# A change to a kernel

A Trainium2 kernel in raw Bass. Each change is traced through the code before it is run; then its result is given, and at the end why.

## The inputs

From the reference program:

~~~python
kernel_name = 'mk_seq_preln_d1_jaxref_r8_72a439'
_drawn_inputs = setup_inputs
def setup_inputs(seed: int=0):
    np.random.seed(seed)
    _w = jnp.asarray
    def _L0_attn_setup():
        import jax, jax.numpy as jnp
        import numpy as np
        B, N, D = (4, 512, 128)
        H, F = (16, 128)
        HD = D // H
        key = jax.random.key(seed)
        k1, k2, k3, k4, k5 = jax.random.split(key, 5)
        x = jax.random.normal(k1, (B, N, D), dtype=jnp.float32)
        W_qkv = jax.random.normal(k2, (3 * D, D), dtype=jnp.float32) * np.sqrt(2.0 / D)
        proj = jax.random.normal(k3, (H, HD, F), dtype=jnp.float32) / np.sqrt(HD)
        W_out = jax.random.normal(k4, (D, D), dtype=jnp.float32) * np.sqrt(2.0 / D)
        b_out = jnp.zeros((D,), dtype=jnp.float32)
        return {'x': x, 'W_qkv': W_qkv, 'proj': proj, 'W_out': W_out, 'b_out': b_out}
    _L0_attn_in = _L0_attn_setup()
    def _L0_ffn_setup():
        import jax, jax.numpy as jnp
        import numpy as np
        EMBED_DIM = 128
        HIDDEN_DIM = 512
        NUM_EXPERTS = 8
        TOP_K = 2
        key = jax.random.key(seed)
        ks = jax.random.split(key, 4)
        std1 = float(np.sqrt(2.0 / EMBED_DIM))
        std2 = float(np.sqrt(2.0 / HIDDEN_DIM))
        x = jax.random.normal(ks[0], (1, 256, EMBED_DIM), dtype=jnp.float32)
        w_router = jax.random.normal(ks[1], (EMBED_DIM, NUM_EXPERTS), dtype=jnp.float32) * 0.02
        w1 = jax.random.normal(ks[2], (NUM_EXPERTS, EMBED_DIM, HIDDEN_DIM), dtype=jnp.float32) * std1
        b1 = jnp.zeros((NUM_EXPERTS, HIDDEN_DIM), dtype=jnp.float32)
        w2 = jax.random.normal(ks[3], (NUM_EXPERTS, HIDDEN_DIM, EMBED_DIM), dtype=jnp.float32) * std2
        b2 = jnp.zeros((NUM_EXPERTS, EMBED_DIM), dtype=jnp.float32)
        return {'x': x, 'w_router': w_router, 'w1': w1, 'b1': b1, 'w2': w2, 'b2': b2}
    _L0_ffn_in = _L0_ffn_setup()
    _d = {'L0_attn_x': _L0_attn_in['x'], 'L0_attn_W_qkv': _L0_attn_in['W_qkv'], 'L0_attn_proj': _L0_attn_in['proj'], 'L0_attn_W_out': _L0_attn_in['W_out'], 'L0_attn_b_out': _L0_attn_in['b_out'], 'L0_ffn_w_router': _L0_ffn_in['w_router'], 'L0_ffn_w1': _L0_ffn_in['w1'], 'L0_ffn_b1': _L0_ffn_in['b1'], 'L0_ffn_w2': _L0_ffn_in['w2'], 'L0_ffn_b2': _L0_ffn_in['b2']}
    _x0 = _d['L0_attn_x']
    _d['L0_attn_x'] = jax.random.normal(jax.random.fold_in(jax.random.key(seed), 1), (8, 256, 128), dtype=_x0.dtype)
    del _x0
    return _d
def setup_inputs(seed=0):
    import zlib
    import numpy as np
    out = dict(_drawn_inputs(seed))
    spreads = {'L0_attn_b_out': (0.0, 0.1), 'L0_ffn_b1': (0.0, 0.377), 'L0_ffn_b2': (0.0, 0.378)}
    factors = {}
    for name, (base, spread) in spreads.items():
        noise = np.random.default_rng([zlib.crc32(name.encode()), seed]).standard_normal(out[name].shape)
        drawn = base * np.exp(spread * noise) if base else spread * noise
        out[name] = jnp.asarray(drawn.astype(out[name].dtype))
    for name, factor in factors.items():
        out[name] = (out[name] * factor).astype(out[name].dtype)
    return out
~~~

## The kernel

This version passes the check below. Parts that the changes do not touch are left out, as marked.

~~~python
import math
from contextlib import ExitStack
import concourse.bass as bass
from concourse import mybir
F32 = mybir.dt.float32
F32R = mybir.dt.float32r
BF16 = mybir.dt.bfloat16
U32 = mybir.dt.uint32
I32 = mybir.dt.int32
ALU = mybir.AluOpType
ACT = mybir.ActivationFunctionType
AX = mybir.AxisListType
P = 128
D = 128
B, N = 8, 256
T = B * N // P
TPB = N // P
H, HD, F = 16, 8, 128
G = 4
HG = H // G
KS = 97
U = 16
RING = 4
FR = 8
SLOT = 16
CH = 4
TC = T // CH
E, HID = 8, 512
C = HID // P
EPS = 1e-5
WARM_UP = 3
CONSTS = 5
RT = 4
NR = T // RT
ROW = 130
BT = 256
CAP = T * P + BT
NB = 23
EARLY = 5
NSMALL = 4
NBIG = NB - NSMALL - EARLY
ER = 3
TRASH = E * CAP
XG_ROWS = TRASH + BT
FAR = 1 << 20
XS = 6
WS = 4
YS = 4
GS = 3
MS = 4
GT = 512
TG = GT // P
NG = T // TG
CV = dict(expert=(0, E), base=(E, 2 * E), thr=(2 * E, 3 * E), one=(3 * E, 4 * E), full=(4 * E, 5 * E),
          following=(5 * E, 6 * E), half=(6 * E, 7 * E), blk=(7 * E, 7 * E + NB), blkrow=(7 * E + NB, 7 * E + 2 * NB))
CV_COLS = 7 * E + 2 * NB
def build(nc, x, wqkvT, proj3, woT, bout, wr, wcat, b1, b2, ident, upper, cvec, dest, xg, y2, out):
    with ExitStack() as ctx:
        def sb(name, shape, dt=F32):
            return ctx.enter_context(nc.sbuf_tensor(name, shape, dt))
        def ps(name, shape):
            return ctx.enter_context(nc.psum_tensor(name, shape, F32))
        def sem(name):
            return ctx.enter_context(nc.semaphore(name))
# ... lines 65 to 80 left out
        fill = sb("fill", [P, 2, ROW])
        half_neg = sb("half_neg", [P, TC])
        warm = sb("warm", [P, 1])
        x_all = sb("x_all", [P, T, D])
        stats = sb("stats", [P, T, 6])
        mv = sb("mv", [P, T, 2])
# ... lines 87 to 91 left out
        stack = sb("stack", [P, 2, G, 2, N], F32R)
        exps = sb("exps", [P, RING, 512])
        feats = sb("feats", [P, FR, 512])
        kvT = sb("kvT", [P, 2 * F])
        kv_z = sb("kv_z", [F, H, 2 * SLOT])
        atT = sb("atT", [P, 2 * N])
        rden = sb("rden", [P, TPB * H])
        attn = sb("attn", [P, TPB, D])
        attnT = sb("attnT", [D, N])
        stats2 = sb("stats2", [P, TPB, 6])
        mv2 = sb("mv2", [P, TPB, 2])
        rstd2 = sb("rstd2", [P, TPB])
        xn2 = sb("xn2", [P, 2, 2, RT, ROW])
        xn2T = sb("xn2T", [D, 2, N])
        lmax = sb("lmax", [P, T])
        ls = sb("ls", [P, T, E])
        lexp = sb("lexp", [P, T, E])
        lsum = sb("lsum", [P, T])
        top8 = sb("top8", [P, T, 8])
        etop = sb("etop", [P, T, 2])
        topi = sb("topi", [P, T, 8], U32)
        topf = sb("topf", [P, T, 2])
        chosen = sb("chosen", [P, T, 2, E])
        mask = sb("mask", [P, T, E], BF16)
        run = sb("run", [P, NR, E], BF16)
        part = sb("part", [P, E])
        rank_s = sb("rank_s", [P, RT, E])
        prod = sb("prod", [P, RT, 2, E])
        posf = sb("posf", [P, T, 2])
        posu = sb("posu", [P, T, 2], U32)
        nblk = sb("nblk", [P, E])
        nfloor = sb("nfloor", [P, E])
        odd = sb("odd", [P, E])
        odd_upto = sb("odd_upto", [P, E])
        small = sb("small", [P, E])
        small_upto = sb("small_upto", [P, E])
        big = sb("big", [P, E + 1])
        small_row = sb("small_row", [P, E + 1])
        taken_upto = sb("taken_upto", [P, E + 1])
        taken = sb("taken", [P, E + 1])
        from_row = sb("from_row", [P, E])
        first_row = sb("first_row", [P, 1])
# ... lines 134 to 141 left out
        endi = sb("endi", [P, E], I32)
# ... lines 143 to 149 left out
        def of_spare(n):
            given[0] += n
            assert given[0] <= 4 * HID
            return spare[:, given[0] - n:given[0]]
# ... lines 154 to 158 left out
        over = of_spare(E * E).rearrange("p (e j) -> p e j", e=E)
# ... lines 160 to 181 left out
        def gel_of(ring, k, a):
            return ring[k % GS][:, a, :].rearrange("p (c n) -> p c n", c=2)[:, :, 0:halves(k) * P]
        def cvec_of(name):
            return cv[:, CV[name][0]:CV[name][1]]
# ... lines 186 to 194 left out
        count_ps = [x_ps[:, 2 * T * E + E * i:2 * T * E + E * (i + 1)] for i in range(2)]
# ... lines 196 to 239 left out
        x1_done = sem("x1_done")
        l2_stats = sem("l2_stats")
        l2_mv = sem("l2_mv")
        l2_veps = sem("l2_veps")
        l2_rstd = sem("l2_rstd")
# ... lines 245 to 249 left out
        wlo_done = sem("wlo_done")
# ... lines 251 to 265 left out
        count_mm = sem("count_mm")
        counted = sem("counted")
        bias_set = sem("bias_set")
        list_done = sem("list_done")
        ends_done = sem("ends_done")
        fill_set = sem("fill_set")
        filled = sem("filled")
# ... lines 273 to 293 left out
        def xnT_bank(c):
            return x_ps if c % 2 == 0 else kv_ps
        def halves(k):
            return 1 if k >= NB - NSMALL else 2
        def outs(k):
            return sum(halves(i) for i in range(k))
        def sent_upto(s, k):
            return 16 * sum(halves(i) for i in range(s, k, YS))
        def tiles_of(r):
            return r * RT, (r + 1) * RT
        block = ctx.enter_context(nc.Block())
        @block.sync
        def _(sp):
# ... lines 307 to 317 left out
            def stack_batch(b):
                k = b % 2
                for g in range(G):
                    there = stack_first[g] if b == 0 else stack_in[k]
                    rows = slice(32 * g, 32 * g + 32)
                    for at, src in ((0, hi_v), (32, lo_v), (64, hi_v)):
                        sp.dma_start(st_f[at:at + 32, k, g, :, :], src[rows, :, b, :]).then_inc(there, 16)
            sp.dma_start(woT_s[:], woT).then_inc(consts_in, 16)
            sp.dma_start(bout_s[:], bout).then_inc(consts_in, 16)
# ... lines 327 to 331 left out
            sp.dma_start(dest_s[:], dest).then_inc(route_in, 16)
            sp.wait_ge(fill_set, 1)
            sp.dma_start(xg[TRASH:TRASH + BT, :].rearrange("(p j) w -> p j w", j=2), fill[:]).then_inc(filled, 16)
            sp.wait_ge(hi_done, 1)
            sp.wait_ge(lo_done, 1)
            stack_batch(0)
            stack_batch(1)
            for b in range(2, B):
# ... lines 340 to 342 left out
                stack_batch(b)
                sp.wait_ge(wlo_done, 2 * (b - 1))
                sp.dma_start(w_raw[:, b % 2, :, :], wcat[b]).then_inc(w_in[b % 2], 16)
            sp.wait_ge(feat_mm, B * U)
            sp.wait_ge(list_done, 2)
            sp.wait_ge(wlo_done, 2 * E)
            sp.wait_ge(vz_done, 2 * B)
            def w1_of(k):
                s = k % WS
                if k >= WS:
                    sp.wait_ge(hid_mm, C * (k - WS + 1))
                    sp.wait_ge(gelu_done, C * (k - WS + 1))
                e = sp.value_load(ei[0:1, k:k + 1], min_val=0, max_val=E - 1)
                sp.dma_start(w1_slot_f[s], w1_f[:, bass.ds(e, 1), :, :]).then_inc(w1_in[s], 16)
            def rows_of(k):
                s = k % XS
                if k >= XS:
                    sp.wait_ge(xT_mm, k - XS + 1)
                    sp.wait_ge(tag_done, k - XS + 1)
                row = sp.value_load(rowi[0:1, k:k + 1], min_val=0, max_val=TRASH)
                sp.dma_start(xgs[:, s, 0:halves(k), :],
                             xg[bass.ds(row, halves(k) * P), :].rearrange("(j p) w -> p j w", p=P)
                             ).then_inc(xg_in[s], 16)
            for k in range(WS):
                w1_of(k)
            for r in range(ER):
                sp.wait_ge(sent[r], 32 * RT)
            for k in range(EARLY):
                rows_of(k)
            sp.wait_ge(ends_done, 1)
            for e in range(E):
                row = sp.value_load(endi[0:1, e:e + 1], min_val=0, max_val=TRASH)
                sp.dma_start(xg[bass.ds(row, BT), :].rearrange("(p j) w -> p j w", j=2), fill[:]).then_inc(filled, 16)
            w1_of(WS)
            sp.wait_ge(list_done, 4)
            for r in range(ER, NR):
                sp.wait_ge(sent[r], 32 * RT)
            sp.wait_ge(filled, 16 * (E + 1))
            rows_of(EARLY)
            for k in range(WS + 1, NB):
# ... lines 383 to 397 left out
        def _(pool):
            pool.memset(half_neg[:], -0.5).then_inc(pool_set, 1)
            pool.memset(fill[:], 0.0).then_inc(pool_set, 1)
            pool.wait_ge(pool_set, 2)
            pool.memset(proj_st[96:97, :].bitcast(F32), 1.0).then_inc(ones_set, 1)
            pool.wait_ge(ones_set, 1)
            pool.memset(fill[:].bitcast(U32)[:, :, D], FAR).then_inc(fill_set, 1)
            pool.wait_ge(fill_set, 1)
            for c in range(CH):
                ts = slice(c * TC, (c + 1) * TC)
                pool.wait_ge(ln_mv, TC * (c + 1))
                pool.tensor_scalar(rstd[:, ts], mv[:, ts, 1], EPS, None, ALU.add).then_inc(ln_veps, 1)
                pool.wait_ge(ln_veps, c + 1)
                pool.tensor_tensor(rstd[:, ts], rstd[:, ts], half_neg[:], ALU.pow).then_inc(ln_rstd, 1)
            pool.wait_ge(ln_rstd, CH)
            for k in range(2):
# ... lines 414 to 422 left out
            def v_z_of(b):
                pool.wait_ge(v_done, b // 2 + 1)
                if b >= 2:
                    pool.wait_ge(feat_used, b * U - (2 * U - 8))
                dst = v_z[:, b % 2, :, :, :].rearrange("p j (s l h) c -> p l (j s) h c", s=2, l=2)
                for l in range(2):
                    pool.tensor_copy(dst[:, l, :, :, SLOT * l:SLOT * l + HD], v_src[:, b, l]).then_inc(vz_done, 1)
            def rstd2_of(b):
                pool.wait_ge(l2_mv, 2 * b + 2)
                pool.tensor_scalar(rstd2[:], mv2[:, :, 1], EPS, None, ALU.add).then_inc(l2_veps, 1)
                pool.wait_ge(l2_veps, b + 1)
                pool.tensor_tensor(rstd2[:], rstd2[:], half_neg[:, 0:TPB], ALU.pow).then_inc(l2_rstd, 1)
            def dest_of(b):
                k, at = b // 2 % 2, TPB * (b % 2)
                if b >= 4:
                    pool.wait_ge(sent[b // 2 - 2], 32 * RT)
                for c in range(2):
                    pool.tensor_copy(xn2_u[:, k, c, at:at + TPB, D], dest_s[:, c, b * TPB:(b + 1) * TPB]).then_inc(dest_set, 1)
            def norm_of(b):
                rstd2_of(b)
                pool.wait_ge(l2_rstd, b + 1)
                k, at = b // 2 % 2, TPB * (b % 2)
                if b >= 4:
                    pool.wait_ge(xn2T_ps, b - 3)
                    pool.wait_ge(xn2_twice, b - 3)
                    pool.wait_ge(sent[b // 2 - 2], 32 * RT)
                for j in range(TPB):
                    t = b * TPB + j
                    pool.tensor_scalar(xn2[:, k, 0, at + j, 0:D], x_all[:, t, :], mv2[:, j, 0:1], rstd2[:, j:j + 1],
                                       ALU.subtract, ALU.mult).then_inc(l2_xn, 1)
                dest_of(b)
            def w_lo_of(e):
                pool.wait_ge(whi_done, 2 * e + 2)
                pool.tensor_tensor(w1[:, e, 1, :], w_raw[:, e % 2, 0, :], w1_f[:, e, 0, :],
                                   ALU.subtract).then_inc(wlo_done, 1)
                pool.tensor_tensor(w2[:, e, :, 1, :], w_raw[:, e % 2, 1, :].rearrange("p (c d) -> p c d", d=D),
                                   w2[:, e, :, 0, :].bitcast(F32), ALU.subtract).then_inc(wlo_done, 1)
            def send(r, c, lo=0, hi=RT):
                t0, t1 = tiles_of(r)
                pool.wait_ge(gates_done, r + 1)
                pool.wait_ge(pos_done, r + 1)
                pool.wait_ge(dest_set, 4 * (r + 1))
                if c:
                    pool.wait_ge(xn2_twice, 2 * (r + 1))
                else:
                    pool.wait_ge(l2_xn, t1)
                for t in range(t0 + lo, t0 + hi):
                    pool.indirect_dma_start(out=xg, out_offset=bass.IndirectOffsetOnAxis(posu[:, t, c:c + 1], 0),
                                            in_=xn2[:, r % 2, c, t - t0, :], in_offset=None, bounds_check=XG_ROWS - 1,
                                            oob_is_err=False).then_inc(sent[r], 16)
            v_z_of(0)
            for b in range(B):
# ... lines 475 to 486 left out
                if b == 5:
                    send(0, 0)
                    send(0, 1)
                if b == 6:
                    w_lo_of(5)
                    w_lo_of(6)
                    send(1, 0)
                if b == 7:
                    w_lo_of(7)
                    send(1, 1)
            rstd2_of(B - 2)
            dest_of(B - 2)
            send(NR - 2, 0)
            send(NR - 2, 1, 0, RT - 1)
            rstd2_of(B - 1)
            dest_of(B - 1)
            send(NR - 2, 1, RT - 1, RT)
            send(NR - 1, 0)
            send(NR - 1, 1)
            for k in range(NB):
                s = k % YS
                pool.wait_ge(tag_done, k + 1)
                for j in range(halves(k)):
                    pool.wait_ge(yout_done, outs(k) + j + 1)
                    pool.indirect_dma_start(out=y2, out_offset=bass.IndirectOffsetOnAxis(tag_u[:, k % MS, j, 0:1], 0),
                                            in_=y_out[s][:, j, :], in_offset=None, bounds_check=2 * T * P - 1,
                                            oob_is_err=False).then_inc(y_sent[s], 16)
        @block.vector
        def _(dve):
            def stats_of(c):
                for t in range(c * TC, (c + 1) * TC):
                    dve.bn_stats(stats[:, t, :], x_all[:, t, :]).then_inc(ln_stats, 1)
                dve.wait_ge(ln_stats, (c + 1) * TC)
                for t in range(c * TC, (c + 1) * TC):
                    dve.bn_aggr(mv[:, t, :], stats[:, t, :]).then_inc(ln_mv, 1)
            def norm_of(c):
                dve.wait_ge(ln_rstd, c + 1)
                if c >= 2:
                    dve.wait_ge(xnT_ps, c - 1)
                for j in range(TC):
                    t = c * TC + j
                    dve.tensor_scalar(xn[:, c % 2, j, :], x_all[:, t, :], mv[:, t, 0:1], rstd[:, t:t + 1],
                                      ALU.subtract, ALU.mult).then_inc(ln_xn, 1)
            def lo_of(c):
                dve.wait_ge(hi_done, c + 1)
                cs = slice(c * TC * P, (c + 1) * TC * P)
                dve.tensor_tensor(qk_lo[:, :, cs], feat_ps[:, 2 * (c % 2):2 * (c % 2) + 2, :],
                                  qk_hi[:, :, cs].bitcast(F32), ALU.subtract).then_inc(lo_done, 1)
# ... lines 535 to 554 left out
                              ALU.subtract).then_inc(proj_split, 1)
            lo_of(2)
            lo_of(3)
            dve.wait_ge(route_in, 3 * 16)
            dve.tensor_copy(upper_b[:], upper_s[:]).then_inc(ones_done, 1)
            by_head = mix_ps[:].rearrange("p (t c) -> p t c", c=SLOT)
            def l2_stats_of(b):
                dve.wait_ge(x1_done, b + 1)
                for j in range(TPB):
                    dve.bn_stats(stats2[:, j, :], x_all[:, b * TPB + j, :]).then_inc(l2_stats, 1)
            def l2_mv_of(b):
                dve.wait_ge(l2_stats, b * 2 + 2)
                for j in range(TPB):
                    dve.bn_aggr(mv2[:, j, :], stats2[:, j, :]).then_inc(l2_mv, 1)
            def den_of(b):
                dve.wait_ge(atok_ps, b + 1)
                dve.tensor_scalar(rden[:], by_head[:, :, HD], 1e-8, None, ALU.add).then_inc(den_done, 1)
            def rden_of(b):
                dve.wait_ge(den_done, b + 1)
                dve.reciprocal(rden[:], rden[:]).then_inc(rden_done, 1)
            def attn_of(b):
                dve.wait_ge(rden_done, b + 1)
                dve.tensor_tensor(attn[:].rearrange("p j (h d) -> p (j h) d", d=HD), by_head[:, :, 0:HD],
                                  rden[:].rearrange("p (t o) -> p t o", o=1).to_broadcast((P, TPB * H, HD)),
                                  ALU.mult).then_inc(attn_done, 1)
            def x1_of(b):
                dve.wait_ge(y_mm, b + 1)
                dve.tensor_tensor(x_b[:, b, :], mix_ps[:, 0:TPB * D], x_b[:, b, :], ALU.add).then_inc(x1_done, 1)
            steps = 0
            def link(ins):
                nonlocal steps
                steps += 1
                ins.then_inc(route, 1)
            def linked():
                dve.wait_ge(route, steps)
            def over_experts(a, n):
                return a.rearrange("p (t o) -> p t o", o=1).to_broadcast((P, n, E))
            def lmax_of(r):
                t0, t1 = tiles_of(r)
                dve.wait_ge(logit_mm, (r + 1) * RT // TPB)
                link(dve.tensor_reduce(lmax[:, t0:t1], logit_ps[:, t0:t1, :], AX.X, ALU.max))
            def shift_of(r):
                t0, t1 = tiles_of(r)
                linked()
                dve.tensor_tensor(ls[:, t0:t1, :], logit_ps[:, t0:t1, :], over_experts(lmax[:, t0:t1], RT),
                                  ALU.subtract).then_inc(shifted, 1)
            def top_of(r):
                t0, t1 = tiles_of(r)
                dve.wait_ge(shifted, r + 1)
                for t in range(t0, t1):
                    ins = dve.max(top8[:, t, :], ls[:, t, :])
                ins.then_inc(topped, 1)
            def top_index_of(r):
                t0, t1 = tiles_of(r)
                dve.wait_ge(topped, r + 1)
                for t in range(t0, t1):
                    ins = dve.max_index(topi[:, t, :], top8[:, t, :], ls[:, t, :])
                link(ins)
            def topf_of(r):
                t0, t1 = tiles_of(r)
                linked()
                link(dve.tensor_copy(topf[:, t0:t1, :], topi[:, t0:t1, 0:2]))
            def chosen_of(r):
                t0, t1 = tiles_of(r)
                linked()
                en = cvec_of("expert").rearrange("p (o e) -> p o e", o=1).to_broadcast((P, 2 * RT, E))
                tf = topf[:, t0:t1, :].rearrange("p t (c o) -> p (t c) o", o=1).to_broadcast((P, 2 * RT, E))
                link(dve.tensor_tensor(chosen[:, t0:t1].rearrange("p t c e -> p (t c) e"), en, tf, ALU.is_equal))
            def mask_of(r):
                t0, t1 = tiles_of(r)
                linked()
                dve.tensor_tensor(mask[:, t0:t1, :], chosen[:, t0:t1, 0, :], chosen[:, t0:t1, 1, :],
                                  ALU.add).then_inc(mask_done, 1)
            def run_of(r):
                t0, t1 = tiles_of(r)
                dve.wait_ge(mask_done, r + 1)
                by_e = mask[:, t0:t1, :].rearrange("p t e -> p e t")
                link(dve.tensor_reduce(part[:], by_e, AX.X, ALU.add))
                linked()
                if r == 0:
                    dve.tensor_copy(run[:, 0, :], part[:]).then_inc(run_done, 1)
                else:
                    dve.wait_ge(run_done, r)
                    dve.tensor_tensor(run[:, r, :], run[:, r - 1, :], part[:], ALU.add).then_inc(run_done, 1)
            def rank_of(r):
                t0, t1 = tiles_of(r)
                dve.wait_ge(rank_mm, r + 1)
                base = cvec_of("base").rearrange("p (o e) -> p o e", o=1).to_broadcast((P, RT, E))
                dve.tensor_tensor(rank_s[:], rank_ps[:, t0:t1, :], base, ALU.add).then_inc(rank_done, 1)
            def prod_of(r):
                t0, t1 = tiles_of(r)
                dve.wait_ge(rank_done, r + 1)
                rank = rank_s[:].rearrange("p t (o e) -> p t o e", o=1).to_broadcast((P, RT, 2, E))
                link(dve.tensor_tensor(prod[:], chosen[:, t0:t1], rank, ALU.mult))
            def pos_of(r):
                t0, t1 = tiles_of(r)
                linked()
                link(dve.tensor_reduce(posf[:, t0:t1, :], prod[:], AX.X, ALU.add))
            def posu_of(r):
                t0, t1 = tiles_of(r)
                linked()
                dve.tensor_copy(posu[:, t0:t1, :], posf[:, t0:t1, :]).then_inc(pos_done, 1)
            def lsum_of(r):
                t0, t1 = tiles_of(r)
                dve.wait_ge(lexp_done, 2 * r + 2)
                link(dve.tensor_reduce(lsum[:, t0:t1], lexp[:, t0:t1, :], AX.X, ALU.add))
            def rsum_of(r):
                t0, t1 = tiles_of(r)
                linked()
                link(dve.reciprocal(lsum[:, t0:t1], lsum[:, t0:t1]))
            def gates_of(r):
                t0, t1 = tiles_of(r)
                linked()
                if r >= 2:
                    dve.wait_ge(sent[r - 2], 32 * RT)
                rs = lsum[:, t0:t1].rearrange("p (t o) -> p t o", o=1).to_broadcast((P, RT, 2))
                dve.tensor_tensor(xn2[:, r % 2, :, :, D + 1].rearrange("p c t -> p t c"), etop[:, t0:t1, :], rs, ALU.mult).then_inc(gates_done, 1)
            def norm2_of(b):
                dve.wait_ge(l2_rstd, b + 1)
                k, at = b // 2 % 2, TPB * (b % 2)
                dve.wait_ge(xn2T_ps, b - 3)
                dve.wait_ge(xn2_twice, b - 3)
                dve.wait_ge(sent[b // 2 - 2], 32 * RT)
                for j in range(TPB):
                    t = b * TPB + j
                    dve.tensor_scalar(xn2[:, k, 0, at + j, 0:D], x_all[:, t, :], mv2[:, j, 0:1], rstd2[:, j:j + 1],
                                      ALU.subtract, ALU.mult).then_inc(l2_xn, 1)
            def stops(upto_e, n):
                return upto_e.rearrange("p (o e) -> p o e", o=1).to_broadcast((P, n, E))
            def numbers(n):
                return cvec_of("blk")[:, 0:n].rearrange("p (k o) -> p k o", o=1).to_broadcast((P, n, E))
            def compared(out, cnt, name, op):
                over_e = cnt.rearrange("p (e o) -> p e o", o=1).to_broadcast((P, E, E))
                steps_e = cvec_of(name).rearrange("p (o j) -> p o j", o=1).to_broadcast((P, E, E))
                return dve.tensor_tensor(out, over_e, steps_e, op)
            def early_blocks():
                n = EARLY
                dve.wait_ge(count_mm, 1)
                compared(over, count_ps[0], "full", ALU.is_ge).then_inc(counted, 1)
                dve.wait_ge(counted, 1)
                link(dve.tensor_reduce(nblk[:], over, AX.X, ALU.add))
                linked()
                link(dve.tensor_tensor_scan(upto[:], cvec_of("one"), nblk[:], 0.0, ALU.mult, ALU.add))
                linked()
                link(dve.tensor_tensor(past[:, 0:n, :], stops(upto[:], n), numbers(n), ALU.is_le))
                link(dve.scalar_tensor_tensor(out=from_row[:], in0=upto[:], scalar=-float(BT),
                                              in1=cvec_of("following"), op0=ALU.mult, op1=ALU.add))
                linked()
                link(dve.tensor_reduce(eblk[:, 0:n], past[:, 0:n, :], AX.X, ALU.add))
                link(dve.tensor_tensor(pastn[:, 0:n, :], past[:, 0:n, :], stops(from_row[:], n), ALU.mult))
                linked()
                dve.tensor_scalar(ei[:, 0:n], eblk[:, 0:n], float(E - 1), None, ALU.min).then_inc(list_done, 1)
                link(dve.tensor_reduce(first[:, 0:n], pastn[:, 0:n, :], AX.X, ALU.max))
                linked()
                link(dve.scalar_tensor_tensor(out=rowf[:, 0:n], in0=first[:, 0:n], scalar=0.0,
                                              in1=cvec_of("blkrow")[:, 0:n], op0=ALU.max, op1=ALU.add))
                linked()
                dve.tensor_scalar(rowi[:, 0:n], rowf[:, 0:n], float(TRASH), None, ALU.min).then_inc(list_done, 1)
                link(dve.tensor_scalar(taken_upto[:, 1:E + 1], upto[:], float(EARLY), None, ALU.min))
                linked()
                dve.wait_ge(taken_set, 1)
                dve.tensor_tensor(taken[:, 0:E], taken_upto[:, 1:E + 1], taken_upto[:, 0:E],
                                  ALU.subtract).then_inc(taken_set, 1)
            def last_blocks():
                n, m, at = NB - EARLY, NBIG, EARLY
                cnt = count_ps[1]
                dve.wait_ge(count_mm, 2)
                compared(over, cnt, "thr", ALU.is_gt).then_inc(counted, 1)
                compared(over_half, cnt, "half", ALU.is_gt).then_inc(counted, 1)
                dve.tensor_tensor(endi[:], cnt, cvec_of("base"), ALU.add).then_inc(ends_done, 1)
                dve.wait_ge(counted, 3)
                dve.wait_ge(taken_set, 2)
                link(dve.tensor_reduce(nblk[:], over, AX.X, ALU.add))
# ... lines 728 to 756 left out
                link(dve.tensor_tensor(pastn[:, 0:m, :], past[:, 0:m, :], stops(from_row[:], m), ALU.mult))
                dve.tensor_scalar(ei[:, at:NB], eblk[:, 0:n], float(E - 1), None, ALU.min).then_inc(list_done, 1)
                linked()
                link(dve.tensor_reduce(first[:, 0:n], pastn[:, 0:n, :], AX.X, ALU.max))
# ... lines 761 to 764 left out
                linked()
                dve.tensor_scalar(rowi[:, at:NB], rowf[:, 0:n], float(TRASH), None, ALU.min).then_inc(list_done, 1)
            def biases_of(full):
                n = EARLY if full else NB - EARLY
                at = 0 if full else EARLY
                dve.wait_ge(list_done, 2 if full else 4)
                mine = eblk[:, 0:n].rearrange("p (k o) -> p k o", o=1).to_broadcast((P, n, E))
                each = cvec_of("expert").rearrange("p (o e) -> p o e", o=1).to_broadcast((P, n, E))
                link(dve.tensor_tensor(is_e[:, 0:n, :], each, mine, ALU.is_equal))
                linked()
                for c in range(C):
                    b1_c = b1_s[:, :, c].rearrange("p (o e) -> p o e", o=1).to_broadcast((P, n, E))
                    link(dve.tensor_tensor(b1_e[:, 0:n, c, :], is_e[:, 0:n, :], b1_c, ALU.mult))
                linked()
                dve.tensor_reduce(b1_blk[:, at:at + n, :], b1_e[:, 0:n, :, :], AX.X, ALU.add).then_inc(bias_set, 1)
            before = {13: lmax_of, 14: shift_of, 15: top_of}
            behind = {0: top_index_of, 1: topf_of, 2: chosen_of, 3: mask_of, 4: run_of, 5: lsum_of, 6: rsum_of,
                      9: rank_of, 10: prod_of, 11: pos_of, 12: posu_of, 13: gates_of}
            for b in range(B):
                for u in range(U):
# ... lines 785 to 804 left out
                    if b >= 1 and u == 15:
                        if b == 1:
                            dve.wait_ge(xb_done, 1)
                        x1_of(b - 1)
            r = NR - 2
            top_index_of(r)
            l2_stats_of(B - 2)
            topf_of(r)
            l2_mv_of(B - 2)
            chosen_of(r)
            mask_of(r)
            run_of(r)
            lsum_of(r)
            rsum_of(r)
            gates_of(r)
            dve.wait_ge(count_mm, 1)
            rank_of(r)
            prod_of(r)
            pos_of(r)
            posu_of(r)
            norm2_of(B - 2)
            den_of(B - 1)
            rden_of(B - 1)
            attn_of(B - 1)
            dve.wait_ge(wlo_done, 2 * E)
            early_blocks()
            x1_of(B - 1)
            l2_stats_of(B - 1)
            l2_mv_of(B - 1)
            biases_of(True)
            norm2_of(B - 1)
            r = NR - 1
            lmax_of(r)
            shift_of(r)
            top_of(r)
            top_index_of(r)
            topf_of(r)
            chosen_of(r)
            mask_of(r)
            run_of(r)
            dve.wait_ge(count_mm, 2)
            rank_of(r)
            prod_of(r)
# ... lines 848 to 853 left out
            def x_lo_of(k):
                dve.wait_ge(xhi_done, k + 1)
                if k >= WS:
                    dve.wait_ge(hid_mm, C * (k - WS + 1))
                w = halves(k) * P
                dve.tensor_tensor(x_lo[k % WS][:, 0:w], xT_ps[k % 2][:, 0:w], x_hi[k % WS][:, 0:w].bitcast(F32),
                                  ALU.subtract).then_inc(xlo_done, 1)
            def gel_hi_of(k):
                dve.wait_ge(gelu_done, C * k + 2)
                if k >= GS:
                    dve.wait_ge(down_mm, k - GS + 1)
                dve.tensor_copy(gel_of(gel_hi, k, 0), gel_of(gel, k, 0)).then_inc(ghi_dve, 1)
            def gel_lo_of(k, a):
                if a:
                    dve.wait_ge(ghi_act, k + 1)
                else:
                    dve.wait_ge(ghi_dve, k + 1)
                dve.tensor_tensor(gel_of(gel_lo, k, a), gel_of(gel, k, a), gel_of(gel_hi, k, a).bitcast(F32),
                                  ALU.subtract).then_inc(glo_done, 1)
            def tag_of(k):
                dve.wait_ge(xg_in[k % XS], 16 * (k // XS + 1))
                if k >= MS:
                    dve.wait_ge(y_sent[(k - MS) % YS], sent_upto((k - MS) % YS, k - MS + 1))
                dve.tensor_copy(tag[:, k % MS, 0:halves(k), :], xgs[:, k % XS, 0:halves(k), D:ROW]).then_inc(tag_done, 1)
            def y_of(k):
                s = k % YS
                dve.wait_ge(ysum_done, outs(k + 1))
                if k >= YS:
                    dve.wait_ge(y_sent[s], sent_upto(s, k))
                for j in range(halves(k)):
                    dve.scalar_tensor_tensor(out=y_out[s][:, j, :], in0=y_ps[k % 2][:, j, D:2 * D],
                                             scalar=tag[:, k % MS, j, 1:2], in1=y_sum[s][:, j, :],
                                             op0=ALU.mult, op1=ALU.add).then_inc(yout_done, 1)
# ... lines 887 to 915 left out
        def _(act):
            def xnT_of(c):
                act.wait_ge(xnT_ps, c + 1)
                if c >= 2:
                    act.wait_ge(v_mm, c - 1)
                act.copy(xnT[:, c % 2, :], xnT_bank(c)[:]).then_inc(xnT_sb, 1)
            def hi_of(c):
                act.wait_ge(qk_mm, c + 1)
                act.copy(qk_hi[:, :, c * TC * P:(c + 1) * TC * P],
                         feat_ps[:, 2 * (c % 2):2 * (c % 2) + 2, :]).then_inc(hi_done, 1)
            def v_of(c):
                act.wait_ge(v_mm, c + 1)
                act.copy(v_all[:, c * TC:(c + 1) * TC, :],
                         mix_ps[:].rearrange("p (t d) -> p t d", d=D)).then_inc(v_done, 1)
# ... lines 930 to 941 left out
            def atT_of(b):
                act.wait_ge(feat_used, b * U + U)
                act.copy(atT[:], at_ps[:]).then_inc(atT_sb, 1)
            def attnT_of(b):
                act.wait_ge(attnT_ps, b + 1)
                act.copy(attnT[:], at_ps[:, 0:N]).then_inc(attnT_sb, 1)
            def xn2T_of(b):
                act.wait_ge(xn2T_ps, b + 1)
                if b >= 2:
                    act.wait_ge(logit_mm, b - 1)
                act.copy(xn2T[:, b % 2, :], at_ps[:, N:2 * N]).then_inc(xn2T_sb, 1)
            def xn2_twice_of(b):
                k, at = b // 2 % 2, TPB * (b % 2)
                act.wait_ge(l2_xn, 2 * b + 2)
                if b >= 4:
                    act.wait_ge(sent[b // 2 - 2], 32 * RT)
                act.copy(xn2[:, k, 1, at:at + TPB, 0:D], xn2[:, k, 0, at:at + TPB, 0:D]).then_inc(xn2_twice, 1)
            def lexp_of(r):
                t0, t1 = tiles_of(r)
                act.wait_ge(shifted, r + 1)
                act.activation(lexp[:, t0:t1, :], ls[:, t0:t1, :], ACT.Exp).then_inc(lexp_done, 1)
                act.wait_ge(topped, r + 1)
                act.activation(etop[:, t0:t1, :], top8[:, t0:t1, 0:2], ACT.Exp).then_inc(lexp_done, 1)
            act.wait_ge(pool_set, 6)
            for b in range(B):
                k = b % 2
                for u in range(U):
# ... lines 969 to 989 left out
                    if b >= 1 and u == 12:
                        attnT_of(b - 1)
                    if u == 13:
                        act.wait_ge(kvz_ps, b + 1)
                        src = kv_ps[:, 2 * F:4 * F].rearrange("p (s h l c) -> p l s h c", s=2, h=HG, l=2)
                        dst = kv_z[:].rearrange("p (s l h) c -> p l s h c", s=2, l=2)
                        for l in range(2):
                            cp = act.copy(dst[:, l, :, :, SLOT * l:SLOT * l + SLOT], src[:, l])
                        cp.then_inc(kvz_sb, 1)
                    if b in (4, 6) and u == 3:
                        lexp_of((b - 4) // 2)
            lexp_of(NR - 2)
            atT_of(B - 1)
            xn2T_of(B - 2)
            xn2_twice_of(B - 2)
            attnT_of(B - 1)
            xn2T_of(B - 1)
            xn2_twice_of(B - 1)
            lexp_of(NR - 1)
            act.activation(warm[:], half_neg[:, 0:1], ACT.Gelu_apprx_tanh)
            def x_hi_of(k):
                act.wait_ge(xT_mm, k + 1)
                if k >= WS:
                    act.wait_ge(hid_mm, C * (k - WS + 1))
                w = halves(k) * P
                act.copy(x_hi[k % WS][:, 0:w], xT_ps[k % 2][:, 0:w]).then_inc(xhi_done, 1)
            def y_hi_of(k):
                s = k % YS
                act.wait_ge(down_mm, k + 1)
                act.wait_ge(tag_done, k + 1)
                if k >= YS:
                    act.wait_ge(yout_done, outs(k - YS + 1))
                for j in range(halves(k)):
                    act.activation(y_sum[s][:, j, :], y_ps[k % 2][:, j, 0:D], ACT.Copy,
                                   scale=tag[:, k % MS, j, 1:2]).then_inc(ysum_done, 1)
# ... lines 1025 to 1050 left out
        def _(pe):
# ... lines 1052 to 1055 left out
            def xnT_of(c):
                pe.wait_ge(ln_xn, TC * (c + 1))
                if c >= 2:
                    pe.wait_ge(xnT_sb, c - 1)
                for j in range(TC):
                    mm = pe.transpose(xnT_bank(c)[:, j * P:(j + 1) * P], xn[:, c % 2, j, :], ident_s[:])
                mm.then_inc(xnT_ps, 1)
            def qk_of(c):
                pe.wait_ge(xnT_sb, c + 1)
                if c >= 2:
                    pe.wait_ge(lo_done, c - 1)
                for s in range(2):
                    mm = pe.matmul(feat_ps[:, 2 * (c % 2) + s, :], wqkvT_s[:, s * D:(s + 1) * D], xnT[:, c % 2, :],
                                   start=True, stop=True)
                mm.then_inc(qk_mm, 1)
            def v_of(c):
                if c:
                    pe.wait_ge(v_done, c)
                for j in range(TC):
                    mm = pe.matmul(mix_ps[:, j * D:(j + 1) * D], xnT[:, c % 2, j * P:(j + 1) * P],
                                   wqkvT_s[:, 2 * D:3 * D], start=True, stop=True)
                mm.then_inc(v_mm, 1)
            def keep_busy(n):
                for _ in range(n):
                    pe.matmul(at_ps[:, 0:3 * D], wqkvT_s[:, 0:P], wqkvT_s[:], start=True, stop=True)
# ... lines 1081 to 1093 left out
            def feature(k, u):
                bank = u % RING
                if u < 8:
                    g, j = u // 2, u % 2
                    mm = pe.matmul(feat_ps[:, bank, :], stack[0:KS, k, g, 1, j * P:(j + 1) * P],
                                   proj_st[:, g * 512:(g + 1) * 512], start=True, stop=True)
                else:
                    for h in (2 * (u - 8), 2 * (u - 8) + 1):
                        mm = pe.matmul(feat_ps[:, bank, (h % 2) * N:(h % 2 + 1) * N],
                                       proj_st[:, h * F:(h + 1) * F], stack[0:KS, k, h // HG, 0, :],
                                       start=True, stop=True)
                mm.then_inc(feat_mm, 1)
            def kv_round(k, u):
                g, j = u // 2, u % 2
                for h in range(HG):
                    mm = pe.matmul(kv_ps[32 * h:32 * h + 32, (g // 2) * F:(g // 2 + 1) * F],
                                   v_z[:, k, j, HG * g + h, :], feats[:, u, h * F:(h + 1) * F],
                                   start=(g % 2 == 0 and j == 0), stop=(g % 2 == 1 and j == 1))
                mm.then_inc(feat_used, 1)
            def attn_round(g):
                for h in range(HG):
                    mm = pe.matmul(at_ps[32 * h:32 * h + 32, (g // 2) * N:(g // 2 + 1) * N],
                                   kv_z[:, HG * g + h, :], feats[:, 2 * g + h // 2, (h % 2) * N:(h % 2 + 1) * N],
                                   start=(g % 2 == 0), stop=(g % 2 == 1))
                mm.then_inc(feat_used, 2)
            def atok_of(b):
                pe.wait_ge(atT_sb, b + 1)
                for j in range(TPB):
                    for s in range(2):
                        mm = pe.transpose(mix_ps[:, (2 * j + s) * P:(2 * j + s + 1) * P],
                                          atT[:, s * N + j * P:s * N + (j + 1) * P], ident_s[:])
                mm.then_inc(atok_ps, 1)
            def attnT_of(b):
                pe.wait_ge(attn_done, b + 1)
                for j in range(TPB):
                    mm = pe.transpose(at_ps[:, j * P:(j + 1) * P], attn[:, j, :], ident_s[:])
                mm.then_inc(attnT_ps, 1)
            def y_of(b):
                pe.wait_ge(attnT_sb, b + 1)
                for j in range(TPB):
                    mm = pe.matmul(mix_ps[:, j * D:(j + 1) * D], attnT[:, j * P:(j + 1) * P], woT_s[:],
                                   start=True, stop=True)
                mm.then_inc(y_mm, 1)
            def xn2T_of(b):
                pe.wait_ge(l2_xn, b * 2 + 2)
                pe.wait_ge(atT_sb, b + 2 if b < B - 1 else B)
                for j in range(TPB):
                    mm = pe.transpose(at_ps[:, N + j * P:N + (j + 1) * P], xn2[:, b // 2 % 2, 0, TPB * (b % 2) + j, 0:D],
                                      ident_s[:])
                mm.then_inc(xn2T_ps, 1)
            def logits_of(b):
                pe.wait_ge(xn2T_sb, b + 1)
                for j in range(TPB):
                    mm = pe.matmul(logit_ps[:, b * TPB + j, :], xn2T[:, b % 2, j * P:(j + 1) * P], wr_s[:],
                                   start=True, stop=True)
                mm.then_inc(logit_mm, 1)
            def ranks_of(r):
                t0, t1 = tiles_of(r)
                pe.wait_ge(mask_done, r + 1)
                pe.matmul(rank_ps[:, t0:t1, :], upper_b[:], mask[:, t0:t1, :], start=True, stop=False)
                if r:
                    pe.wait_ge(run_done, r)
                    earlier = run[:, r - 1, :].rearrange("p (o e) -> p o e", o=1).to_broadcast((P, RT, E))
                    pe.matmul(rank_ps[:, t0:t1, :], ones_b[:], earlier, start=False, stop=False)
                for s in range(1, RT):
                    mm = pe.matmul(rank_ps[:, t0 + s:t1, :], ones_b[:], mask[:, t0:t1 - s, :], start=False,
                                   stop=(s == RT - 1))
                mm.then_inc(rank_mm, 1)
            for b in range(B):
# ... lines 1163 to 1165 left out
                for u in range(U):
# ... lines 1167 to 1187 left out
                    if b >= 1 and u == 7:
                        if b >= 2:
                            pe.wait_ge(x1_done, b - 1)
                        atok_of(b - 1)
                    if b >= 2 and u == (8 if b % 2 else 10):
# ... lines 1193 to 1208 left out
                    if b >= 1 and u == 14:
                        if b == 1:
                            pe.wait_ge(consts_in, 16 * CONSTS)
                        y_of(b - 1)
                    if u == 15:
                        pe.wait_ge(kvz_sb, b + 1)
                        attn_round(0)
            pe.wait_ge(feat_done, B * U)
            for g in (1, 2, 3):
                attn_round(g)
            def counts_of(r, i):
                pe.wait_ge(run_done, r + 1)
                pe.matmul(count_ps[i], ones_b[:], run[:, r, :], start=True, stop=True).then_inc(count_mm, 1)
            ranks_of(NR - 2)
            counts_of(NR - 2, 0)
            pe.wait_ge(x1_done, B - 1)
            atok_of(B - 1)
            xn2T_of(B - 2)
            pe.wait_ge(rank_done, NR - 1)
            pe.wait_ge(counted, 1)
            logits_of(B - 2)
            pe.wait_ge(xn2T_sb, B - 1)
            attnT_of(B - 1)
            y_of(B - 1)
            xn2T_of(B - 1)
            logits_of(B - 1)
            ranks_of(NR - 1)
            counts_of(NR - 1, 1)
            pe.wait_ge(rank_done, NR)
            pe.wait_ge(counted, 3)
            pe.wait_ge(ends_done, 1)
            pe.wait_ge(x1_done, B)
            def x_of(k):
                s = k % XS
                pe.wait_ge(xg_in[s], 16 * (k // XS + 1))
                if k >= 2:
                    pe.wait_ge(xlo_done, k - 1)
                for j in range(halves(k)):
                    mm = pe.transpose(xT_ps[k % 2][:, j * P:(j + 1) * P], xgs[:, s, j, 0:D], ident_s[:])
                mm.then_inc(xT_mm, 1)
# ... lines 1249 to 1302 left out
_OUT = (B, N, D)
def kernel(L0_attn_x, L0_attn_W_qkv, L0_attn_proj, L0_attn_W_out, L0_attn_b_out, L0_ffn_w_router,
# ... lines 1305 to 1315 left out
    for name, row in (("expert", np.arange(E)), ("base", CAP * np.arange(E)), ("thr", BT * np.arange(E)),
                      ("one", np.ones(E)), ("half", BT * np.arange(E) + P), ("full", BT * (np.arange(E) + 1)), ("following", CAP * (np.arange(E) + 1)), ("blk", np.arange(NB)), ("blkrow", BT * np.arange(NB))):
# ... lines 1318 to 1321 left out
    arrays = {
# ... lines 1323 to 1326 left out
        "bout": np.tile(np.asarray(L0_attn_b_out).reshape(1, D), (P, 1)),
# ... lines 1328 to 1338 left out
    args = [nc.dram_tensor(k, v.shape, mybir.dt.from_np(v.dtype), kind="ExternalInput").ap() for k, v in arrays.items()]
    out = nc.dram_tensor("out", (T * P, D), F32, kind="ExternalOutput").ap()
    y2 = nc.dram_tensor("y2", (2 * T * P, D), F32, kind="Internal").ap()
    xg = nc.dram_tensor("xg", (XG_ROWS, ROW), F32, kind="Internal").ap()
# ... lines 1343 to 1346 left out
~~~

## The check

Each version is built for the chip and then run in the instruction-level simulator with its race detector on. The run must end, and the outputs must be finite and agree with the reference within bounds. A version can fail by a data race, a semaphore race, a deadlock, NaN or inf, wrong values, a read of memory that it has not written, or a refusal by the build. The simulator fills memory that was never written with NaN and refuses most reads of bytes that still belong to an earlier tile.

## Change 1, to the kernel above

~~~diff
--- before.py
+++ after.py
@@ -98,9 +98,9 @@
         rden = sb("rden", [P, TPB * H])
         attn = sb("attn", [P, TPB, D])
         attnT = sb("attnT", [D, N])
-        stats2 = sb("stats2", [P, TPB, 6])
-        mv2 = sb("mv2", [P, TPB, 2])
-        rstd2 = sb("rstd2", [P, TPB])
+        stats2 = sb("stats2", [P, 2, TPB, 6])
+        mv2 = sb("mv2", [P, 2, TPB, 2])
+        rstd2 = sb("rstd2", [P, 2, TPB])
         xn2 = sb("xn2", [P, 2, 2, RT, ROW])
         xn2T = sb("xn2T", [D, 2, N])
         lmax = sb("lmax", [P, T])
@@ -121,6 +121,7 @@
         posu = sb("posu", [P, T, 2], U32)
         nblk = sb("nblk", [P, E])
         nfloor = sb("nfloor", [P, E])
+        early_n = sb("early_n", [P, E])
         odd = sb("odd", [P, E])
         odd_upto = sb("odd_upto", [P, E])
         small = sb("small", [P, E])
@@ -370,7 +371,7 @@
             for k in range(EARLY):
                 rows_of(k)
             sp.wait_ge(ends_done, 1)
-            for e in range(E):
+            for e in range(E // 2, E):
                 row = sp.value_load(endi[0:1, e:e + 1], min_val=0, max_val=TRASH)
                 sp.dma_start(xg[bass.ds(row, BT), :].rearrange("(p j) w -> p j w", j=2), fill[:]).then_inc(filled, 16)
             w1_of(WS)
@@ -429,9 +430,9 @@
                     pool.tensor_copy(dst[:, l, :, :, SLOT * l:SLOT * l + HD], v_src[:, b, l]).then_inc(vz_done, 1)
             def rstd2_of(b):
                 pool.wait_ge(l2_mv, 2 * b + 2)
-                pool.tensor_scalar(rstd2[:], mv2[:, :, 1], EPS, None, ALU.add).then_inc(l2_veps, 1)
+                pool.tensor_scalar(rstd2[:, b % 2], mv2[:, b % 2, :, 1], EPS, None, ALU.add).then_inc(l2_veps, 1)
                 pool.wait_ge(l2_veps, b + 1)
-                pool.tensor_tensor(rstd2[:], rstd2[:], half_neg[:, 0:TPB], ALU.pow).then_inc(l2_rstd, 1)
+                pool.tensor_tensor(rstd2[:, b % 2], rstd2[:, b % 2], half_neg[:, 0:TPB], ALU.pow).then_inc(l2_rstd, 1)
             def dest_of(b):
                 k, at = b // 2 % 2, TPB * (b % 2)
                 if b >= 4:
@@ -448,7 +449,7 @@
                     pool.wait_ge(sent[b // 2 - 2], 32 * RT)
                 for j in range(TPB):
                     t = b * TPB + j
-                    pool.tensor_scalar(xn2[:, k, 0, at + j, 0:D], x_all[:, t, :], mv2[:, j, 0:1], rstd2[:, j:j + 1],
+                    pool.tensor_scalar(xn2[:, k, 0, at + j, 0:D], x_all[:, t, :], mv2[:, b % 2, j, 0:1], rstd2[:, b % 2, j:j + 1],
                                        ALU.subtract, ALU.mult).then_inc(l2_xn, 1)
                 dest_of(b)
             def w_lo_of(e):
@@ -496,11 +497,11 @@
                     send(1, 1)
             rstd2_of(B - 2)
             dest_of(B - 2)
-            send(NR - 2, 0)
-            send(NR - 2, 1, 0, RT - 1)
+            send(NR - 2, 0, 0, 2)
             rstd2_of(B - 1)
             dest_of(B - 1)
-            send(NR - 2, 1, RT - 1, RT)
+            send(NR - 2, 0, 2, RT)
+            send(NR - 2, 1)
             send(NR - 1, 0)
             send(NR - 1, 1)
             for k in range(NB):
@@ -561,11 +562,11 @@
             def l2_stats_of(b):
                 dve.wait_ge(x1_done, b + 1)
                 for j in range(TPB):
-                    dve.bn_stats(stats2[:, j, :], x_all[:, b * TPB + j, :]).then_inc(l2_stats, 1)
+                    dve.bn_stats(stats2[:, b % 2, j, :], x_all[:, b * TPB + j, :]).then_inc(l2_stats, 1)
             def l2_mv_of(b):
                 dve.wait_ge(l2_stats, b * 2 + 2)
                 for j in range(TPB):
-                    dve.bn_aggr(mv2[:, j, :], stats2[:, j, :]).then_inc(l2_mv, 1)
+                    dve.bn_aggr(mv2[:, b % 2, j, :], stats2[:, b % 2, j, :]).then_inc(l2_mv, 1)
             def den_of(b):
                 dve.wait_ge(atok_ps, b + 1)
                 dve.tensor_scalar(rden[:], by_head[:, :, HD], 1e-8, None, ALU.add).then_inc(den_done, 1)
@@ -677,7 +678,7 @@
                 dve.wait_ge(sent[b // 2 - 2], 32 * RT)
                 for j in range(TPB):
                     t = b * TPB + j
-                    dve.tensor_scalar(xn2[:, k, 0, at + j, 0:D], x_all[:, t, :], mv2[:, j, 0:1], rstd2[:, j:j + 1],
+                    dve.tensor_scalar(xn2[:, k, 0, at + j, 0:D], x_all[:, t, :], mv2[:, b % 2, j, 0:1], rstd2[:, b % 2, j:j + 1],
                                       ALU.subtract, ALU.mult).then_inc(l2_xn, 1)
             def stops(upto_e, n):
                 return upto_e.rearrange("p (o e) -> p o e", o=1).to_broadcast((P, n, E))
@@ -689,9 +690,9 @@
                 return dve.tensor_tensor(out, over_e, steps_e, op)
             def early_blocks():
                 n = EARLY
-                dve.wait_ge(count_mm, 1)
-                compared(over, count_ps[0], "full", ALU.is_ge).then_inc(counted, 1)
                 dve.wait_ge(counted, 1)
+                link(compared(over, early_n[:], "full", ALU.is_ge))
+                linked()
                 link(dve.tensor_reduce(nblk[:], over, AX.X, ALU.add))
                 linked()
                 link(dve.tensor_tensor_scan(upto[:], cvec_of("one"), nblk[:], 0.0, ALU.mult, ALU.add))
@@ -814,25 +815,26 @@
             chosen_of(r)
             mask_of(r)
             run_of(r)
+            den_of(B - 1)
             lsum_of(r)
+            rden_of(B - 1)
             rsum_of(r)
+            attn_of(B - 1)
             gates_of(r)
             dve.wait_ge(count_mm, 1)
+            dve.tensor_copy(early_n[:], count_ps[0]).then_inc(counted, 1)
             rank_of(r)
             prod_of(r)
             pos_of(r)
             posu_of(r)
-            norm2_of(B - 2)
-            den_of(B - 1)
-            rden_of(B - 1)
-            attn_of(B - 1)
-            dve.wait_ge(wlo_done, 2 * E)
-            early_blocks()
             x1_of(B - 1)
             l2_stats_of(B - 1)
             l2_mv_of(B - 1)
+            norm2_of(B - 2)
+            norm2_of(B - 1)
+            dve.wait_ge(wlo_done, 2 * E)
+            early_blocks()
             biases_of(True)
-            norm2_of(B - 1)
             r = NR - 1
             lmax_of(r)
             shift_of(r)
@@ -1000,13 +1002,18 @@
                         lexp_of((b - 4) // 2)
             lexp_of(NR - 2)
             atT_of(B - 1)
+            attnT_of(B - 1)
             xn2T_of(B - 2)
             xn2_twice_of(B - 2)
-            attnT_of(B - 1)
             xn2T_of(B - 1)
             xn2_twice_of(B - 1)
             lexp_of(NR - 1)
             act.activation(warm[:], half_neg[:, 0:1], ACT.Gelu_apprx_tanh)
+            act.wait_ge(fill_set, 1)
+            act.wait_ge(ends_done, 1)
+            for e in range(E // 2):
+                row = act.value_load(endi[0:1, e:e + 1], min_val=0, max_val=TRASH)
+                act.dma_start(xg[bass.ds(row, BT), :].rearrange("(p j) w -> p j w", j=2), fill[:]).then_inc(filled, 16)
             def x_hi_of(k):
                 act.wait_ge(xT_mm, k + 1)
                 if k >= WS:
@@ -1219,17 +1226,17 @@
             def counts_of(r, i):
                 pe.wait_ge(run_done, r + 1)
                 pe.matmul(count_ps[i], ones_b[:], run[:, r, :], start=True, stop=True).then_inc(count_mm, 1)
+            pe.wait_ge(x1_done, B - 1)
+            atok_of(B - 1)
             ranks_of(NR - 2)
             counts_of(NR - 2, 0)
-            pe.wait_ge(x1_done, B - 1)
-            atok_of(B - 1)
+            attnT_of(B - 1)
+            y_of(B - 1)
             xn2T_of(B - 2)
             pe.wait_ge(rank_done, NR - 1)
             pe.wait_ge(counted, 1)
             logits_of(B - 2)
             pe.wait_ge(xn2T_sb, B - 1)
-            attnT_of(B - 1)
-            y_of(B - 1)
             xn2T_of(B - 1)
             logits_of(B - 1)
             ranks_of(NR - 1)
~~~

### Trace

1. The diff, in order.
- `stats2`, `mv2`, `rstd2` gain a dimension of 2 indexed by `b % 2`. `early_n` [P, E] is new.
- SP writes the end fills of experts 4..7 only; ACT writes those of 0..3 (`endi`, `xg`, `filled`).
- Pool `rstd2_of` and `norm_of`, and DVE `l2_stats_of`, `l2_mv_of` and `norm2_of`, use the parity.
- Pool's tail splits `send(NR - 2, 0)` around `rstd2_of(7)` and sends copy 1 whole afterwards.
- `early_blocks` compares `early_n` instead of `count_ps[0]`; its `count_mm` wait goes, and `counted` 1 now comes from a copy.
- DVE's tail moves den/rden/attn(7), x1(7), l2(7), both `norm2_of` calls and `early_blocks`.
- ACT's `attnT_of(7)` precedes `xn2T_of(6)`. PE's `atok_of(7)` precedes `ranks_of(2)`, and attnT/y(7) precede `xn2T_of(6)`.

2. Shapes and growth. `rstd2[:, b % 2]` is [P,2], `mv2[:, b % 2, :, 1]` is [P,2], and `half_neg[:, 0:TPB]` is [P,2]. The scalars `mv2[:, b % 2, j, 0:1]` and `rstd2[:, b % 2, j:j + 1]` are [P,1] fp32. `early_n` is [P,8], as `count_ps[0]` is. Growth is 48+16+8+32 = 104 bytes per partition; the total cannot be formed from the printed lines.

3. Does parity lose an order over the statistics? `l2_mv_of(7)` writes `mv2[:,1]`, last read by batch 5. Pool's norm(5) leads through `l2_xn`, PE's xn2T and logits(5) to `logit_mm` 6, which DVE's `lmax_of(2)` waited for. The same holds for slot 0 with batches 4 and 6. Pool's `rstd2_of(7)` waits for `l2_mv` 16 and writes slot 1, while DVE's `norm2_of(6)` may still be reading slot 0. These are disjoint, which is what the second slot buys. Producers are named alike: `l2_rstd` 7 gates `norm2_of(6)` and 8 gates `norm2_of(7)`.

4. Tail cycle, attention branch. PE waits for `x1_done` 7 (DVE's x1(6), at b=7 u=15), then `atok_of(7)` waits for `atT_sb` 8. ACT reaches `atT_of(7)` after `lexp_of(2)`, which needs `shifted` 3 and `topped` 3, both from `before` at u=14 and 15. PE's `ranks_of(2)` needs `mask_done` 3, which DVE issues before it blocks in `den_of(7)` on `atok_ps` 8. PE's `attnT_of(7)` needs `attn_done` 8: DVE needs `lexp_done` 6 and `den_done`, `rden_done` of its own. ACT's `attnT_of(7)` then gives `attnT_sb` 8, PE's `y_of(7)` gives `y_mm` 8, and DVE's `x1_of(7)` proceeds. Before that, DVE passes `count_mm` 1 and `rank_mm` 3, both issued by PE ahead of attnT. No cycle.

5. Tail cycle, norm branch. `norm2_of(6)` needs `l2_rstd` 7; Pool reaches it on `l2_mv` 14. `norm2_of(7)` needs 8: Pool first does `dest_of(6)` (`sent[1]`) and `send(2,0,0,2)`, needing `gates_done` 3, `pos_done` 3, `dest_set` 12 and `l2_xn` 12. DVE issues gates(2) and posu(2) before x1(7), and `l2_mv` 16 before `norm2_of(6)`. Batches 0..5 give the other two counts. PE's `xn2T_of(6)` waits for `l2_xn` 14, from the first `norm2_of`, and ACT's order attnT, xn2T(6), xn2T(7) equals PE's. It closes.

6. PSUM banks under the new order. `atok_of(7)` writes `mix_ps` after x1(6) has read it. `y_of(7)` writes it after `attn_done` 8, through attnT, so DVE's `by_head` reads are over. `attnT_of(7)` writes `at_ps[:,0:256]` after `atT_sb` 8. `xn2T_of(6)` writes the other half of that bank: is ACT still reading the first half? `y_of(7)` earlier on PE waited for `attnT_sb` 8, so no. `xn2T_of(7)` follows `xn2T_sb` 7.

7. Bank `x_ps`. Ranks, counts and logits share it, and the Trainium skill's page on PSUM makes any two engines in one bank and quadrant collide. DVE's copy of `count_ps[0]` follows `count_mm` 1; PE's next write there is `logits_of(6)`, behind `rank_done` 3 and `counted` 1. `count_mm` comes from the matmul after the ranks. `early_blocks` now runs while logits(6) may be writing, but it reads `early_n` in SBUF. `ranks_of(3)` waits for `mask_done` 4, behind shift(3). Clean.

8. `counted` values. Copy 1, then `over` and `over_half` in `last_blocks` make 3. PE waits for 1 and 3; DVE's waits are 1 and 3. All increments are by DVE, in order. `early_n` is read after `counted` 1; `over` is reduced after `linked()`. `over` lies in `spare`, and `wlo_done` 16 still precedes `early_blocks`.

9. Interleaving den(7) among the routing steps: does a `linked()` count go wrong? den, rden and attn do not use `route`; `rsum_of` and `gates_of` wait for `steps`, covering the latest link. `rden` and `attn` are overwritten after `atok_ps` 8, later on PE than attnT(6), which waited for `attn_done` 7.

10. Sends. Round 2: 2 + 2 + 4 indirect DMAs of 16 = 128 = `32 * RT`. Copy-1 sends need `xn2_twice` 6, set by batches 0..5. SP's early waits on `sent[2]` therefore end. Gates(2) wrote column D+1 of slot 0 after `sent[0]`; `dest_of(7)` writes slot 1 after `sent[1]`.

11. `norm2_of(6)` and `(7)` back to back write slot 1, positions 0..1 and 2..3. Waits: `xn2T_ps` 3 and 4, `xn2_twice` 3 and 4, `sent[1]` 128. No overlap.

12. ACT's fills. It waits for `fill_set` 1 and `ends_done` 1, then loads `endi[0:1, e]`. `ends_done` is behind DVE's `last_blocks`, which needs PE's logits(7) and ranks(3) and `lexp_of(3)`; ACT has issued xn2T(7), twice(7) and lexp(3) already. Lines 848 to 853 are left out, but ACT's prior offerings are complete. A DMA from ACT is legal: HWDGE by the Trainium skill's DMA page.

13. Can `filled` be met early by mixed queues? Increments: trash 16, SP 4×16, ACT 4×16 = 144. The only printed wait is `16 * (E + 1)` = 144, the total, so every DMA must have landed. Regions [end_e, end_e+256) lie inside each expert's CAP (2048+256), disjoint from each other and from rows holding tokens. Early blocks are full blocks counted after three rounds, so their reads do not reach an end row. `rows_of(EARLY)` follows the wait. Removing half of SP's loop takes no wait with it.

14. Forecast. The riskiest new access is PE's logits(6) into `x_ps` while `early_blocks` runs, closed by the copy into `early_n` with `counted` 1. Next is the two-queue `filled`, closed by its wait for the whole 144. No fault was found; residual risk sits in left-out lines and address-dependent `xg` accesses. The version should pass.

Verdict before the run: it passes the check (chance of passing: 87 in 100).

### Result

The version passed the check. It also gave the right result on a Trainium2 chip.

## Why change 1 passed

A near version failed with a data race:

~~~text
RaceCondition: Single-core race (core 0)
WRITE(mv2) without proper synchronization with prior op READ(mv2) which is Pool instruction #109, but this WRITE is only synchronized with Pool instructions through #100.
Prior Instruction I-1263 :  PL TensorScalarPtr wait:S[l2_mv]>=14 out=[dt.float32@rstd2_set:[[2, 128], [1, 2]]] in=[dt.float32@mv2_set+1:[[4, 128], [2, 2]], 0.00001] op0=AluOpType.add reverse0=False op1=AluOpType.bypass reverse1=False apply_transpose=False is_tensor_scalar_addr=False is_scalar_tensor_tensor=False is_tensor_tensor_scan=False negate_second_output=False  update:S[l2_veps]++1
[cut]
~~~

From that version to this one (the hunks that bear on the fault; one other is left out):

~~~diff
--- before.py
+++ after.py
@@ -99,7 +99,7 @@
         attn = sb("attn", [P, TPB, D])
         attnT = sb("attnT", [D, N])
-        stats2 = sb("stats2", [P, TPB, 6])
-        mv2 = sb("mv2", [P, TPB, 2])
-        rstd2 = sb("rstd2", [P, TPB])
+        stats2 = sb("stats2", [P, 2, TPB, 6])
+        mv2 = sb("mv2", [P, 2, TPB, 2])
+        rstd2 = sb("rstd2", [P, 2, TPB])
         xn2 = sb("xn2", [P, 2, 2, RT, ROW])
         xn2T = sb("xn2T", [D, 2, N])
@@ -431,7 +431,7 @@
             def rstd2_of(b):
                 pool.wait_ge(l2_mv, 2 * b + 2)
-                pool.tensor_scalar(rstd2[:], mv2[:, :, 1], EPS, None, ALU.add).then_inc(l2_veps, 1)
+                pool.tensor_scalar(rstd2[:, b % 2], mv2[:, b % 2, :, 1], EPS, None, ALU.add).then_inc(l2_veps, 1)
                 pool.wait_ge(l2_veps, b + 1)
-                pool.tensor_tensor(rstd2[:], rstd2[:], half_neg[:, 0:TPB], ALU.pow).then_inc(l2_rstd, 1)
+                pool.tensor_tensor(rstd2[:, b % 2], rstd2[:, b % 2], half_neg[:, 0:TPB], ALU.pow).then_inc(l2_rstd, 1)
             def dest_of(b):
                 k, at = b // 2 % 2, TPB * (b % 2)
@@ -563,9 +563,9 @@
                 dve.wait_ge(x1_done, b + 1)
                 for j in range(TPB):
-                    dve.bn_stats(stats2[:, j, :], x_all[:, b * TPB + j, :]).then_inc(l2_stats, 1)
+                    dve.bn_stats(stats2[:, b % 2, j, :], x_all[:, b * TPB + j, :]).then_inc(l2_stats, 1)
             def l2_mv_of(b):
                 dve.wait_ge(l2_stats, b * 2 + 2)
                 for j in range(TPB):
-                    dve.bn_aggr(mv2[:, j, :], stats2[:, j, :]).then_inc(l2_mv, 1)
+                    dve.bn_aggr(mv2[:, b % 2, j, :], stats2[:, b % 2, j, :]).then_inc(l2_mv, 1)
             def den_of(b):
                 dve.wait_ge(atok_ps, b + 1)
@@ -679,5 +679,5 @@
                 for j in range(TPB):
                     t = b * TPB + j
-                    dve.tensor_scalar(xn2[:, k, 0, at + j, 0:D], x_all[:, t, :], mv2[:, j, 0:1], rstd2[:, j:j + 1],
+                    dve.tensor_scalar(xn2[:, k, 0, at + j, 0:D], x_all[:, t, :], mv2[:, b % 2, j, 0:1], rstd2[:, b % 2, j:j + 1],
                                       ALU.subtract, ALU.mult).then_inc(l2_xn, 1)
             def stops(upto_e, n):
~~~

The fragile place is DVE's new tail: `x1_of(B - 1)`, `l2_stats_of(B - 1)` and `l2_mv_of(B - 1)` now precede `norm2_of(B - 2)`. Before the change, `norm2_of(6)` came first. Its `dve.wait_ge(l2_rstd, b + 1)`, for 7, ordered DVE after Pool's `rstd2_of(6)`, and only then did `l2_mv_of(7)` overwrite `mv2`.

With one buffer the new order loses that protection. The near run names the read: Pool's TensorScalarPtr I-1263, `wait:S[l2_mv]>=14`, which is `rstd2_of(6)` reading `mv2`, Pool instruction #109. The write is synchronized only through #100. The message as cut here does not print the writer; the only printed instruction that writes `mv2` is `dve.bn_aggr` in `l2_mv_of`, and the call after batch 6's is batch 7's.

Here `mv2[:, b % 2]` puts batch 6 in slot 0 and batch 7 in slot 1. Slot 1 was last used by batch 5, and DVE passed `logit_mm` 6 in `lmax_of(2)`, which stands behind that batch's `l2_xn`. The same index keeps batch 6's mean and `rstd2` for `norm2_of(6)`; with one buffer it would read batch 7's mean (not run).

The deciding rule, from code and message: a write needs a wait covering the other engine's earlier read. Without it the near version could also go wrong on a chip (not run).

The trace in hindsight. The forecast was right. Step 3 decided it: it asked about the parity and gave each slot its last reader, batch 5 for slot 1 and batch 4 for slot 0, with `logit_mm` 6 behind both. It credited the second slot with separating `rstd2_of(7)` from `norm2_of(6)`; the pair in the message, Pool's read in `rstd2_of(6)` against the write of `mv2`, falls under the same split but was not spelled out.

Step 7's shared bank rests on left-out definitions of `logit_ps` and `rank_ps`; step 12's need for `lexp_of(3)` rests on left-out lines; step 13's "only printed wait" leaves hidden ones open. For the inputs run, the result settles the address-dependent `xg` doubt.

To carry over. When a producer of the next batch is moved ahead of a consumer whose wait also protected a shared buffer, check which wait still covers the other engine's earlier read, or that the two batches now use separate slots in every writer and reader.
